# A change to a kernel

A Trainium2 kernel in raw Bass. Each change is traced through the code before it is run; then its result is given, and at the end why.

## The inputs

From the reference program:

~~~python
kernel_name = 'mk_recurrent_d2_jaxref_r8_a2fcf8'
~~~

The reference program's inputs, by name, type and shape:

~~~text
L0_attn_x: float32 [1, 2048, 256]
L0_attn_gamma: float32 [256]
L0_attn_Wq: float32 [256, 2048]
L0_attn_Wkv: float32 [256, 256]
L0_attn_Wo: float32 [2048, 256]
L0_ffn_gate_W_packed: int32 [2048, 128]
L0_ffn_gate_scales: float32 [2048, 8]
L0_ffn_up_W_packed: int32 [2048, 128]
L0_ffn_up_scales: float32 [2048, 8]
L0_ffn_down_W_packed: int32 [256, 1024]
L0_ffn_down_scales: float32 [256, 64]
L1_attn_Wq: float32 [256, 256]
L1_attn_bq: float32 [256]
L1_attn_Wk: float32 [256, 256]
L1_attn_bk: float32 [256]
L1_attn_Wv: float32 [256, 256]
L1_attn_bv: float32 [256]
L1_attn_Wo: float32 [256, 256]
L1_attn_bo: float32 [256]
L1_ffn_router_weight: float32 [256, 64]
L1_ffn_gate_proj: float32 [64, 256, 96]
L1_ffn_up_proj: float32 [64, 256, 96]
L1_ffn_down_proj: float32 [64, 96, 256]
~~~

## The kernel

This version passes the check below. Parts that the changes do not touch are left out, as marked.

~~~python
import math
from contextlib import ExitStack
import numpy as np
import concourse.bass as bass
from concourse import mybir
F32 = mybir.dt.float32
# ... lines 7 to 12 stand in the diff
AX = mybir.AxisListType
P = 128
N = 2048
D = 256
NT = N // P
KT = D // P
CH = 512
NC = N // CH
TPC = CH // P
EPS = 1e-5
HEADS = 16
DH = 128
HD = D // HEADS
# ... lines 26 to 29 left out
NBLK = 16
E, I, TOPK = 64, 96, 8
CAP = 2 * (512 * TOPK) // E
NEG = -3.0e38
HALVES = [(0, 0), (1, 0), (0, 1)]
KTHALVES = [(k, ab) for k in range(KT) for ab in HALVES]
WO_SCALE, O_SCALE = 64.0, 1 / 8
PSCALE = 1024.0
WSCALE = 64.0
class Tally:
    def __init__(self, sem):
        self.sem = sem
        self.n = 0
    def need(self, eng, k=1):
        self.n += k
        eng.wait_ge(self.sem, self.n)
    def give_back(self, eng):
        if self.n:
            eng.sem_inc(self.sem, -self.n)
        self.n = 0
class Chain:
    def __init__(self, eng, sem):
        self.eng = eng
        self.t = Tally(sem)
    def __call__(self, ins):
        ins.then_inc(self.t.sem, 1)
# ... lines 56 to 60 left out
def setup_phase(nc, io, mem):
    with ExitStack() as ctx:
        sb = lambda n, s, d=F32: ctx.enter_context(nc.sbuf_tensor(n, s, d))
        ps = lambda n, s, d=F32: ctx.enter_context(nc.psum_tensor(n, s, d))
        sem = lambda n: ctx.enter_context(nc.semaphore(n))
# ... lines 66 to 74 left out
        ra = sb("rope_a0", [P, CH])
        rb = sb("rope_b0", [P, CH])
        xT = [sb(f"xT0{part}", [P, KT, N], F16) for part in range(2)]
        cos, sin = sb("cosT", [P, N]), sb("sinT", [P, N])
# ... lines 79 to 82 left out
        VP = [ps(f"VP{i}", [P, CH]) for i in range(2)]
        x_in = [sem(f"x_in{i}") for i in range(2)]
        const_in = sem("const_in")
        wide_in, wide_free, x_out = [sem(f"wide_in{i}") for i in range(2)], sem("wide_free"), sem("x_out")
        pool0, wide_done = sem("pool0"), sem("wide_done")
        dve0, stat_ready, rstd_ready = sem("dve0"), sem("stat_ready"), sem("rstd_ready")
        xn_ready, xg_ready = sem("xn_ready"), sem("xg_ready")
        turned, t_out, x_high, x_low = sem("turned0"), sem("t_out0"), sem("x_high"), sem("x_low")
        k_done, k_free, v_done, v_high, v_out = (sem(n) for n in ("k_done", "k_free", "v_done", "v_high", "v_out"))
# ... lines 92 to 94 left out
        def _(sp):
# ... lines 96 to 102 left out
            sp.dma_start(cos[:], io["cos"]).then_inc(const_in, 16)
            sp.dma_start(sin[:], io["sin"]).then_inc(const_in, 16)
            sp.dma_start(wkv[:], io["Wkv"].rearrange("(k p) n -> p k n", p=P)).then_inc(const_in, 16)
            def load_wide(n):
# ... lines 107 to 112 left out
                else:
                    rows = slice(4 * DH * (n - 4), 4 * DH * (n - 3))
                    sp.dma_start(wide[:, n % 2].rearrange("p k n -> p (k n)").rearrange("p (h c) -> p h c", h=4),
                                 io["Wo"][rows, :].rearrange("(h d) c -> d h c", d=DH)).then_inc(wide_in[n % 2], 16)
# ... lines 117 to 125 left out
        def _(pool):
            pool.memset(mhalf[:], -0.5).then_inc(pool0, 1)
            own = Chain(pool, wide_done)
            def reciprocal_root(k):
                pool.wait_ge(stat_ready, NT * (k + 1))
                pool.tensor_scalar(rstd[:, k, :], mv[:, k, :, 1], EPS, None, ALU.add).then_inc(pool0, 1)
                pool.wait_ge(pool0, k + 2)
                pool.tensor_tensor(rstd[:, k, :], rstd[:, k, :], mhalf[:], ALU.pow).then_inc(rstd_ready, 1)
            def split_wide(n):
                src = wide[:, n % 2]
                if n < 4:
                    pool.wait_ge(wide_in[n % 2], 4 * 16 * (n // 2 + 1))
                    high, low = (w[:, :, CH * n:CH * (n + 1)] for w in mem.wq)
                else:
                    pool.wait_ge(wide_in[n % 2], 2 * 4 * 16 + 16 * (n // 2 - 1))
                    own(pool.tensor_scalar(src, src, WO_SCALE, None, ALU.mult))
                    src = src.rearrange("p k n -> p (k n)").rearrange("p (h c) -> p h c", h=4)
                    high, low = (w[:, 4 * (n - 4):4 * (n - 3), :] for w in mem.wo)
# ... lines 144 to 149 stand in the diff
            reciprocal_root(1)
            for n in range(4, 8):
                split_wide(n)
        @block.vector
        def _(v):
            own = Chain(v, dve0)
            for k, src, dst, ready in ((0, mem.x, xn, xn_ready), (1, xn, xg, xg_ready)):
                for t in range(NT):
                    if k == 0 and t in (0, TPC):
                        v.wait_ge(x_in[t // TPC], 16 if t == 0 else 16 * (NC - 1))
                    ins = v.bn_stats(st[:, k, t, :], src[:, t, :])
                    ins.then_inc(dve0, 1)
                    own.t.n += 1
                    if k == 1 and t % 2:
# ... lines 164 to 166 left out
                        now = slice(P * (t - 1), P * (t + 1))
# ... lines 168 to 183 left out
                for t in range(NT):
                    v.tensor_scalar(dst[:, t, :], src[:, t, :], mv[:, k, t, 0:1], rstd[:, k, t:t + 1],
                                    ALU.subtract, ALU.mult).then_inc(ready, 1)
                v.wait_ge(ready, NT)
            for n in range(NT // 2, NT):
# ... lines 189 to 191 left out
                now = slice(P * t, P * (t + 2))
# ... lines 193 to 196 left out
            def finish_keys(i):
                cs = slice(CH * i, CH * (i + 1))
                v.wait_ge(k_done, i + 1)
                v.tensor_tensor(ra[:], KP[i % 2][:], cos[:, cs], ALU.mult).then_inc(dve0, 1)
                v.tensor_tensor(rb[0:64], KP[i % 2][64:P], sin[64:P, cs], ALU.mult).then_inc(dve0, 1)
                own.t.n += 2
                own(v.tensor_tensor(rb[64:P], KP[i % 2][0:64], sin[0:64, cs], ALU.mult))
                own(v.tensor_tensor(ra[:], ra[:], rb[:], ALU.add))
                own(v.tensor_scalar(ra[:], ra[:], float(DH) ** -0.5, None, ALU.mult))
                own(v.tensor_copy(mem.kT[0][:, cs], ra[:]))
                v.tensor_tensor(mem.kT[1][:, cs], ra[:], mem.kT[0][:, cs], ALU.subtract).then_inc(k_free, 1)
                v.wait_ge(k_free, i + 1)
# ... lines 209 to 216 stand in the diff
        def _(pe):
            pe.wait_ge(const_in, 7 * 16)
            n = 0
            for k, src, ready in ((0, xn, xn_ready), (1, xg, xg_ready)):
                for t in range(NT):
                    pe.wait_ge(ready, t + 1)
                    if n % 2 == 0 and n >= 8:
                        if n < NT + 8:
# ... lines 225 to 241 left out
            def values(i):
                if i >= 2:
                    pe.wait_ge(v_out, i - 1)
# ... lines 245 to 253 left out
        def _(act):
            act.wait_ge(const_in, 7 * 16)
            for n in range(2 * NT // 2):
                k, t = n // (NT // 2), 2 * n % NT
                act.wait_ge(turned, n + 1)
                tp = TP[n % 4][:].rearrange("p (a k) c -> p k a c", a=2)
                dst = (xT, mem.gxT)[k][0][:, :, P * t:P * (t + 2)].rearrange("p k (a c) -> p k a c", a=2)
                for j in range(KT):
                    if k == 0:
                        ins = act.copy(dst[:, j], tp[:, j])
                    else:
                        ins = act.activation(dst[:, j], tp[:, j], ACT.Copy, scale=gam[:, j:j + 1])
# ... lines 266 to 325 stand in the diff
                USES.append(("piece", (u, p)))
            if u in ASK:
                USES.append(("ask", ASK[u]))
        USE = {x: n for n, x in enumerate(USES)}
        def slot_free(pe, n):
            if n < NS:
                return
            kind, what = USES[n - NS]
            if kind == "piece":
# ... lines 335 to 390 stand in the diff
        def _(pool):
            own = Chain(pool, s["pool"])
            def rotate(i, r):
# ... lines 394 to 431 stand in the diff
                pool.sem_inc(s["unpacked"], 1)
            for r in range(4):
                rotate(0, r)
            for i in range(NT):
# ... lines 436 to 443 stand in the diff
                n = USE["ask", (i, half)]
                t = TILES[i]
                slot_free(pe, n)
                for h in range(8):
                    at = P * (8 * half + h)
                    for m, (j, (a, b)) in enumerate(KTHALVES):
                        ins = pe.matmul(S[n % NS][:, P * h:P * (h + 1)], mem.wq[a][:, j, at:at + P],
                                        mem.gxT[b][:, j, P * t:P * (t + 1)], start=(m == 0), stop=(m == len(KTHALVES) - 1))
                ins.then_inc(s["q_done"], 1)
            def scores(u, p):
# ... lines 454 to 456 left out
                if h % 4 == 0 and p == 0:
                    pe.wait_ge(s["q_ready"], 4 * i + h // 4 + 1)
                slot_free(pe, n)
                p0, p1 = pieces(u)[p]
                for k0 in range(p0, p1, CH):
                    k1 = min(p1, k0 + CH)
                    diagonal = k1 == P * (t + 1)
                    for m, (a, b) in enumerate(HALVES):
                        ins = pe.matmul(S[n % NS][:, k0 - p0:k1 - p0], qT[i % 2][a][:, P * h:P * (h + 1)], mem.kT[b][:, k0:k1],
                                        start=(m == 0), stop=(m == len(HALVES) - 1 and not diagonal))
                    if diagonal:
# ... lines 468 to 492 stand in the diff
                if k < len(UNITS):
                    for p in range(len(pieces(k))):
# ... lines 495 to 505 stand in the diff
            def row_max(u, p):
                p0, p1 = pieces(u)[p]
                n = USE["piece", (u, p)]
                src = S[n % NS][:, 0:p1 - p0]
                v.wait_ge(s["scores_done"], NUMBER[u, p] + 1)
                r = u % 4
                if not large(u):
                    v.tensor_reduce(negmax[:, r:r + 1], src, AX.X, ALU.max, negate=True).then_inc(s["negmax_ready"], 1)
                    return
                own(v.tensor_reduce(piecemax[:, r, p:p + 1], src, AX.X, ALU.max))
# ... lines 516 to 564 stand in the diff
                    fields(FIELDS[k])
        @block.scalar
        def _(act):
            def exponent(u, p):
                n = NUMBER[u, p]
                p0, p1 = pieces(u)[p]
                if p == 0:
                    act.wait_ge(s["negmax_ready"], u + 1)
# ... lines 573 to 594 stand in the diff
            def take_queries(i, half):
                n = USE["ask", (i, half)]
                act.wait_ge(s["q_done"], 2 * i + half + 1)
                if 2 * i + half > 0:
                    act.wait_ge(s["qraw_free"], 2 * i + half)
                act.copy(qraw[:], S[n % NS][:]).then_inc(s["qraw_in"], 1)
# ... lines 601 to 623 stand in the diff
        sb = lambda n, s, d=F32: ctx.enter_context(nc.sbuf_tensor(n, s, d))
        ps = lambda n, s, d=F32: ctx.enter_context(nc.psum_tensor(n, s, d))
        sem = lambda n: ctx.enter_context(nc.semaphore("m0_" + n))
        sq = sb("sq", [P, 2, CH])
        th = sb("th", [P, 2, CH])
        hid = sb("hid", [P, 2, CH])
        hid_part = [sb(f"hid_part{i}", [P, 4, CH], F16) for i in range(2)]
        thf = sb("thf", [P, TPC, D])
        xT = [sb(f"xT{part}", [P, KT, N + CH], F16) for part in range(2)]
# ... lines 633 to 638 left out
        s = {n: sem(n) for n in names.split()}
# ... lines 640 to 657 left out
        def _(pe):
# ... lines 659 to 673 left out
            def down(b):
                jt, nib = b // 2, b % 2
# ... lines 676 to 678 left out
                for q in range(TPC):
                    for n, (x, y) in enumerate(HALVES):
                        ins = pe.matmul(F[:, q, :], hid_part[x][:, b % 4, P * q:P * (q + 1)],
                                        mem.W[nib][y][:, 2, 2 * P * jt:2 * P * (jt + 1)],
                                        start=(b == 0 and q % 2 == 0 and n == 0), stop=(b == NBLK - 1 and n == 2),
                                        skip_group_check=True)
# ... lines 685 to 690 left out
            with pe.Fori(0, NC) as c4:
                for b in range(NBLK):
                    if b == NBLK - 2:
                        pe.wait_ge(s["xt_rest"], 2 * 16)
                    later = bank_of(b + 2) == bank_of(b)
# ... lines 696 to 703 left out
        def _(act):
            t_ = {n: Tally(s[n]) for n in "gate_act poly hid_ready f_done thf_free".split()}
            with act.Fori(0, NC) as c4:
                def square(b):
                    t_["gate_act"].need(act)
                    act.activation(sq[:, b % 2, :], G[bank_of(b)][:], ACT.Square, scale=1 / WSCALE).then_inc(s["squared"], 1)
                square(0)
                for b in range(NBLK):
                    t_["poly"].need(act)
                    act.activation(th[:, b % 2, :], sq[:, b % 2, :], ACT.Tanh, scale=0.7978845608028654 / WSCALE).then_inc(s["tanhed"], 1)
# ... lines 714 to 716 left out
                    act.copy(hid_part[0][:, b % 4, :], hid[:, b % 2, :]).then_inc(s["hid_high"], 1)
                t_["thf_free"].need(act)
                t_["f_done"].need(act)
                act.activation(thf[:], F[:], ACT.Tanh, scale=0.5 / WSCALE).then_inc(s["f_tanhed"], 1)
# ... lines 721 to 723 left out
        def _(v):
            own = Chain(v, s["dve"])
            t_ = {n: Tally(s[n]) for n in "gate_dve squared tanhed hid_high f_tanhed".split()}
            v.sem_inc(s["f_free"], 1)
            with v.Fori(0, NC) as c4:
                def low(b):
# ... lines 730 to 754 left out
        def _(pool):
# ... lines 756 to 765 left out
            with pool.Fori(0, NC) as c4:
                now = bass.ds(c4 * TPC, TPC)
# ... lines 768 to 773 left out
def project1_phase(nc, io, mem, l1):
    with ExitStack() as ctx:
        sb = lambda n, s, d=F32: ctx.enter_context(nc.sbuf_tensor(n, s, d))
        ps = lambda n, s, d=F32: ctx.enter_context(nc.psum_tensor(n, s, d))
        sem = lambda n: ctx.enter_context(nc.semaphore("p1_" + n))
# ... lines 779 to 789 left out
        mask, seen = sb("mask1", [P, NT, E], BF16), sb("seen", [P, NT, E], BF16)
        before, ones = sb("before", [P, P], BF16), sb("ones_bf", [P, P], BF16)
# ... lines 792 to 799 left out
        VP = ps("VQ", [P, D])
# ... lines 801 to 825 left out
        def _(pool):
# ... lines 827 to 838 left out
            def low(n):
# ... lines 840 to 886 left out
        def _(act):
            for n in range(NT // 2):
                act.wait_ge(s["turned"], n + 1)
                tp = TP[n % 2][:].rearrange("p (a k) c -> p k a c", a=2)
                dst = mem.xT[:, :, 2 * P * n:2 * P * (n + 1)].rearrange("p k (a c) -> p k a c", a=2)
# ... lines 892 to 900 left out
            for n in range(2 * KT * NC):
# ... lines 902 to 905 left out
                bias, scale = ((bqs, float(HD) ** -0.5), (bk, 1.0))[a]
                act.activation(qf[:, n % 4, :], MP[n % 3][:], ACT.Identity, bias=bias[:, m:m + 1], scale=scale)
                act.activation(part_of(n, 0), MP[n % 3][:], ACT.Identity,
                               bias=bias[:, m:m + 1], scale=scale).then_inc(s["p_out"], 1)
# ... lines 910 to 974 left out
def layer1_stream(nc, io, mem, l1):
    with ExitStack() as ctx:
        sb = lambda n, s, d=F32: ctx.enter_context(nc.sbuf_tensor("s_" + n, s, d))
        ps = lambda n, s, d=F32: ctx.enter_context(nc.psum_tensor("s_" + n, s, d))
        sem = lambda n: ctx.enter_context(nc.semaphore("s1_" + n))
        NQ, NE, EP = 4, 3, 2
        ks = [sb(f"ks{i}", [P, 4, N], BF16) for i in range(2)]
        qs = [sb(f"qs{i}", [P, 4, CH], BF16) for i in range(NQ)]
        PT = sb("PT1", [P, 2, 4, CH])
        oT = sb("oT1", [P, CH])
# ... lines 985 to 988 left out
        rinv = sb("rinv1", [P, 4, 4])
        rows = sb("rows", [P, NE, EP, D])
# ... lines 991 to 993 left out
        th, hid = sb("the", [I, EP, P]), sb("hide", [I, EP, P])
        res = sb("res", [P, 2, EP, D])
        wo, bo = sb("wo1", [P, KT, D]), sb("bo", [P, D])
# ... lines 997 to 999 left out
        got = mem.xT[:].rearrange("p k (b c) -> p k b c", c=D)
        ST = [ps(f"ST{i}", [P, 2, CH]) for i in range(2)]
        MX = [ps(f"MX{i}", [P, CH]) for i in range(2)]
        O = ps("O1", [P, CH])
        TR = ps("TR", [P, CH])
# ... lines 1005 to 1012 left out
        CHUNKS = [(g, c) for g in range(4) for c in range(NC)]
        UNITS = [(j, kb) for j, (g, c) in enumerate(CHUNKS) for kb in range(4 * c + 4)]
# ... lines 1015 to 1135 left out
        def _(pe):
# ... lines 1137 to 1233 left out
            def project(n):
                if n == 0:
                    pe.wait_ge(s["wo_in"], 2 * 16)
                t_["cT_ready"].need(pe)
                t_["tr_free"].need(pe)
                for a in range(2):
                    for k in range(KT):
                        ins = pe.matmul(TR[:, D * a:D * (a + 1)], cT[:, n % 2, 2 * P * k + P * a:2 * P * k + P * (a + 1)], wo[:, k, :],
                                        start=(k == 0), stop=(k == KT - 1))
                ins.then_inc(s["y_done"], 1)
# ... lines 1244 to 1253 left out
            for u, (j, kb) in enumerate(UNITS):
                now = maxes_at(u)
# ... lines 1256 to 1338 left out
        def _(v):
# ... lines 1340 to 1363 left out
            def pass_max(j):
# ... lines 1365 to 1369 left out
                v.sem_inc(s["msb_ready"], 1)
            def finish(j):
                g, c = CHUNKS[j]
                t_["tr_done"].need(v)
                now = TR[:].rearrange("p (q h d) -> p q h d", q=4, h=4)
# ... lines 1375 to 1378 left out
                v.sem_inc(s["tr_free"], 1)
                if g == 3:
                    v.sem_inc(s["ctx_ready"], 1)
            def hidden(p):
# ... lines 1383 to 1387 left out
                v.sem_inc(s["hid_ready"], 1)
                v.sem_inc(s["tr_free"], 1)
            def combine(n):
                t, k = n // TOPK, n % TOPK
                f, w = mem.f[:, t, :], l1.weight[:, t, k:k + 1]
                if k == 0:
                    v.wait_ge(s[f"taken{t % 2}"], 16 * TOPK * (t // 2 + 1))
                    v.tensor_scalar(f, got[:, t % 2, 0], w, None, ALU.mult).then_inc(s["combined"], 1)
                else:
                    v.wait_ge(s["combined"], n)
                    v.scalar_tensor_tensor(f, got[:, t % 2, k], w, f, ALU.mult, ALU.add).then_inc(s["combined"], 1)
# ... lines 1399 to 1401 left out
            def finish_output(n):
                bias = bo[:].rearrange("p (a c) -> p a c", a=1).broadcast_to([P, 2, D])
                now = slice(2 * n, 2 * n + 2)
                t_["y_done"].need(v)
                own(v.tensor_tensor(att[:, n % 2], TR[:].rearrange("p (a c) -> p a c", a=2), bias, ALU.add))
                v.sem_inc(s["tr_free"], 1)
                own(v.scalar_tensor_tensor(gate[:, n % 2], gate[:, n % 2], 0.5, att[:, n % 2], ALU.mult, ALU.mult))
                v.tensor_tensor(mem.x[:, now, :], mem.x[:, now, :], gate[:, n % 2], ALU.add).then_inc(s["out_ready"], 1)
            for n in range(AHEAD):
                maximum(n)
            for u, (j, kb) in enumerate(UNITS):
                now = maxes_at(u)
# ... lines 1414 to 1441 left out
        sb = lambda n, s, d=F32: ctx.enter_context(nc.sbuf_tensor(n, s, d))
        mem.xT = sb("xT", [P, KT, N])
# ... lines 1444 to 1446 left out
        mem.v1 = sb("v1", [P, NT, HEADS, 32])
        mem.f = l1.xn
        mem.ctx = mem.acc
# ... lines 1450 to 1453 left out
def build(nc, io):
    mem = Memory()
    with ExitStack() as ctx:
        sb = lambda n, s, d=F32: ctx.enter_context(nc.sbuf_tensor(n, s, d))
        sem = lambda n: ctx.enter_context(nc.semaphore(n))
        dram = lambda n, s, d=F32: nc.dram_tensor(n, s, d, kind="Internal").ap()
        mem.xe = dram("xe", [E * CAP, D])
        mem.ye = dram("ye", [E * CAP, D])
        mem.qd = dram("qd", [3, D, N], BF16)
        mem.kd = dram("kd", [3, D, N], BF16)
        mem.md = dram("md", [4 * NC, 48, P], BF16)
        mem.xe_zeroed = sem("xe_zeroed")
        mem.x = sb("x", [P, NT, D])
        mem.acc = sb("acc", [P, NT, D])
        mem.ident = sb("ident", [P, P])
        mem.ident_bf = sb("ident_bf", [P, P], BF16)
        mem.mask_bf = sb("mask_bf", [P, P], BF16)
        mem.maskT_bf = sb("maskT_bf", [P, P], BF16)
        mem.xTd = dram("xTd", [2, P, KT, N], F16)
        mem.accd = dram("accd", [P, NT, D])
        with ExitStack() as layer0:
            with ExitStack() as attn0:
# ... lines 1476 to 1482 stand in the diff
                mem.W = [[layer0.enter_context(nc.sbuf_tensor(f"W{i}{part}", [P, 3, N], F16, side="right")) for part in range(2)]
                         for i in range(2)]
                attention0_phase(nc, io, mem)
            mlp0_phase(nc, io, mem)
        layer1(nc, io, mem)
def constants():
    inv = (1.0 / 10000.0 ** (np.arange(0, DH, 2, dtype=np.float32) / np.float32(DH))).astype(np.float32)
    freqs = (np.arange(N, dtype=np.float32)[:, None] * inv[None, :]).astype(np.float32).T
    cos, sin = np.cos(freqs).astype(np.float32), np.sin(freqs).astype(np.float32)
    slopes = (np.float32(2.0 ** (-8.0 / HEADS)) ** np.arange(1, HEADS + 1, dtype=np.float32)).astype(np.float32)
# ... lines 1493 to 1513 left out
def layouts(a):
# ... lines 1515 to 1522 left out
    scales = [gate_like(a["L0_ffn_gate_scales"]), gate_like(a["L0_ffn_up_scales"]),
# ... lines 1524 to 1539 left out
    arrays, io = {}, {}
    for name, a in {**layouts({k: np.asarray(v) for k, v in inputs.items()}), **constants()}.items():
        arrays["in_" + name] = a
        io[name] = nc.dram_tensor("in_" + name, a.shape, mybir.dt.from_np(a.dtype), kind="ExternalInput").ap()
# ... lines 1544 to 1547 left out
~~~

## The check

Each version is built for the chip and then run in the instruction-level simulator with its race detector on. The run must end, and the outputs must be finite and agree with the reference within bounds. A version can fail by a data race, a semaphore race, a deadlock, NaN or inf, wrong values, a read of memory that it has not written, or a refusal by the build. The simulator fills memory that was never written with NaN and refuses most reads of bytes that still belong to an earlier tile.

## Change 1, to the kernel above

~~~diff
--- before.py
+++ after.py
@@ -7,6 +7,7 @@
 BF16 = mybir.dt.bfloat16
 F16 = mybir.dt.float16
 I32 = mybir.dt.int32
+U16 = mybir.dt.uint16
 U32 = mybir.dt.uint32
 ALU = mybir.AluOpType
 ACT = mybir.ActivationFunctionType
@@ -144,6 +145,7 @@
                 own(pool.tensor_copy(high, src))
                 own(pool.tensor_tensor(low, src, high, ALU.subtract))
                 pool.sem_inc(wide_free, 1)
+            own(pool.memset(mem.v[0][:, :, DH:DH + 1], 1 / (PSCALE * O_SCALE)))
             reciprocal_root(0)
             for n in range(4):
                 split_wide(n)
@@ -209,8 +211,8 @@
             def finish_values(i):
                 v.wait_ge(v_high, i + 1)
                 rows = slice(4 * i, 4 * i + 4)
-                v.tensor_tensor(mem.v[1][:, rows, :], VP[i % 2][:].rearrange("p (a c) -> p a c", a=4),
-                                mem.v[0][:, rows, :], ALU.subtract).then_inc(v_out, 1)
+                v.tensor_tensor(mem.v[1][:, rows, 0:DH], VP[i % 2][:].rearrange("p (a c) -> p a c", a=4),
+                                mem.v[0][:, rows, 0:DH], ALU.subtract).then_inc(v_out, 1)
             for what, i in ORDER:
                 finish_keys(i) if what == "k" else finish_values(i)
         @block.tensor
@@ -266,60 +268,64 @@
                 ins.then_inc(x_high, 1)
             for i in range(NC):
                 act.wait_ge(v_done, i + 1)
-                act.copy(mem.v[0][:, 4 * i:4 * i + 4, :], VP[i % 2][:].rearrange("p (a c) -> p a c", a=4)).then_inc(v_high, 1)
+                act.copy(mem.v[0][:, 4 * i:4 * i + 4, 0:DH], VP[i % 2][:].rearrange("p (a c) -> p a c", a=4)).then_inc(v_high, 1)
 def attention0_phase(nc, io, mem):
     with ExitStack() as ctx:
         sb = lambda n, s, d=F32: ctx.enter_context(nc.sbuf_tensor("a_" + n, s, d))
         ps = lambda n, s, d=F32: ctx.enter_context(nc.psum_tensor("a_" + n, s, d))
         sem = lambda n: ctx.enter_context(nc.semaphore("a0_" + n))
         HALF = N // 2
-        HB = HALF // P
-        NS, NP, NR, NPT = 3, 3, 4, 6
+        NS, NP, NR, NPT, NO = 3, 3, 5, 6, 3
+        OW = DH + 1
         room = [x[:].rearrange("p t c -> p (t c)").bitcast(F16) for x in (mem.x, mem.acc)]
-        extra = sb("PT", [P, 2, 2, HALF], F16)
-        PT = [[room[0][:, (2 * i + a) * HALF:(2 * i + a + 1) * HALF] if i < 4 else extra[:, i - 4, a] for a in range(2)]
-              for i in range(NPT)]
-        PT = [[x.rearrange("p (b q) -> p b q", q=P) for x in pair] for pair in PT]
+        extra = sb("PT", [P, 2, 2 * HALF], F16)
+        PT = [room[0][:, 2 * HALF * i:2 * HALF * (i + 1)] if i < 4 else extra[:, i - 4] for i in range(NPT)]
+        PT = [x.rearrange("p (b q) -> p b q", q=P) for x in PT]
         qT = [[room[1][:, (2 * i + a) * N:(2 * i + a + 1) * N] for a in range(2)] for i in range(2)]
         probs = sb("probs", [P, NP, HALF])
-        rows = [sb(f"rows{a}", [P, NR, HALF], F16) for a in range(2)]
-        oT = [sb(f"oT{a}", [P, 2, P], F16) for a in range(2)]
+        rows = sb("rows", [P, NR, 2 * HALF], F16)
+        orow = sb("orow", [P, 2, 4 * DH], F16)
+        oT = sb("oT", [P, 3, 4, P], F16)
         piecemax = sb("piecemax", [P, 4, 2])
-        negmax, total, rinv = sb("negmax", [P, 4]), sb("total", [P, 4]), sb("rinv", [P, 4])
-        rowsum = sb("rowsum", [P, 4, 2])
-        qraw = sb("qraw", [P, HALF])
-        ra, rb = sb("ra", [P, CH]), sb("rb", [P, CH])
-        cos, sin = sb("cos", [P, 2, P]), sb("sin", [P, 2, P])
+        negmax, rinv = sb("negmax", [P, 4]), sb("rinv", [P, 4])
+        qraw, qswap = sb("qraw", [P, HALF]), sb("qswap", [P, HALF])
+        cos, sin = sb("cos", [P, P]), sb("sin", [P, P])
         ybuf = sb("ybuf", [P, D])
         raw = sb("raw", [P, 3, P], I32)
-        scl = sb("scl", [P, 2, 3, P])
-        mag, sgn = sb("mag", [P, 2, 3, P], I32), sb("sgn", [P, 2, 3, P], I32)
+        scl = sb("scl", [P, 3, P])
+        sign = sb("sign", [P, 3, P], U16)
+        bits = sb("bits", [P, 2, 3, P], U16)
         val = sb("val", [P, 3, P])
-        val2, sgf = (x[:, 0:3 * P].rearrange("p (m n) -> p m n", m=3) for x in (ra, rb))
         S = [ps(f"S{i}", [P, HALF]) for i in range(NS)]
         O = ps("O", [P, CH])
         Y = ps("Y", [P, CH])
-        names = ("scores_done negmax_ready probs_done rinv_ready rows_high rows_low o_done oT_high oT_ready y_step y_done "
-                 "y_free q_done qraw_in qraw_free q_ready rope_in0 rope_in1 rope_done raw_in raw_free scl_in0 scl_in1 fields_ready unpacked "
-                 "acc_out dve act pool")
-        s = {n: sem(n) for n in names.split() + [f"pt_in{i}" for i in range(NPT)]}
+        names = ("scores_done negmax_ready probs_done rows_high rows_low o_done rinv_ready o_high o_low y_step "
+                 "y_free q_done qraw_in qraw_free q_ready rope_in rope_done raw_in scl_in fields_ready "
+                 "unpacked acc_out dve pool swap_in")
+        s = {n: sem(n) for n in names.split() + [f"pt_in{i}" for i in range(NPT)] + [f"ot_in{i}" for i in range(3)]}
         block = ctx.enter_context(nc.Block())
         TILES = list(range(NT - 1, -1, -1))
         UNITS = [(i, h) for i in range(NT) for h in range(HEADS)]
+        def columns(u):
+            return P * (TILES[UNITS[u][0]] + 1)
         def pieces(u):
-            nk = P * (TILES[UNITS[u][0]] + 1)
-            return [(k0, min(nk, k0 + HALF)) for k0 in range(0, nk, HALF)]
+            return [(k0, min(columns(u), k0 + HALF)) for k0 in range(0, columns(u), HALF)]
         PIECES = [(u, p) for u in range(len(UNITS)) for p in range(len(pieces(u)))]
         NUMBER = {x: n for n, x in enumerate(PIECES)}
         def large(u):
             return len(pieces(u)) == 2
         def lag(u):
+            return 3 if large(u) else 4 if columns(u) > CH else 5
+        def later(u):
             return 3 if large(u) else 4
-        DUE = {}
+        WEIGH, PROJECT = {}, {}
         for u in range(len(UNITS)):
-            DUE.setdefault(u + lag(u), []).append(u)
-        STEPS = len(UNITS) + lag(len(UNITS) - 1) + 1
-        ASK = {(i - 1) * HEADS + 4 * half: (i, half) for i in range(1, NT) for half in range(2)}
+            WEIGH.setdefault(u + lag(u), []).append(u)
+            if u % 2:
+                PROJECT.setdefault(u + lag(u) + later(u), []).append(u // 2)
+        STEPS = max(PROJECT) + 1
+        ASK = {(i - 1) * HEADS + 6 * half: (i, half) for i in range(1, NT) for half in range(2)}
+        FIELDS = {b * HEADS + 10 + 2 * a: 2 * b + a for b in range(NBLK) for a in range(2)}
         USES = [("ask", (0, 0)), ("ask", (0, 1))]
         for u in range(len(UNITS)):
             for p in range(len(pieces(u))):
@@ -335,56 +341,64 @@
                 pe.wait_ge(s["probs_done"], NUMBER[what] + 1)
             else:
                 pe.wait_ge(s["qraw_in"], 2 * what[0] + what[1] + 1)
-        BLOCKS = [2] * 6 + [1] * 4 + [0] * 6
-        FIRST_BLOCK = [sum(BLOCKS[:i]) for i in range(NT)]
-        FIELDS = {}
-        for i in range(NT):
-            for n in range(BLOCKS[i]):
-                for a in range(2):
-                    FIELDS[i * HEADS + ((4, 5), (12, 13))[n][a]] = 2 * (FIRST_BLOCK[i] + n) + a
         @block.sync
         def _(sp):
             def load_rope(i):
                 t = TILES[i]
-                if i >= 2:
-                    sp.wait_ge(s["rope_done"], 4 * (i - 1))
-                for dst, src in ((cos, "cos"), (sin, "sin")):
-                    sp.dma_start(dst[:, i % 2, :], io[src][:, P * t:P * (t + 1)]).then_inc(s[f"rope_in{i % 2}"], 16)
+                now = slice(P * t, P * (t + 1))
+                if i >= 1:
+                    sp.wait_ge(s["rope_done"], 4 * i)
+                sp.dma_start(cos[:], io["cos"][:, now]).then_inc(s["rope_in"], 16)
+                for a, b in ((0, 64), (64, 0)):
+                    sp.dma_start(sin[a:a + 64, :], io["sin"][b:b + 64, now]).then_inc(s["rope_in"], 16)
+            def swap_queries(i, half):
+                sp.wait_ge(s["qraw_in"], 2 * i + half + 1)
+                for a, b in ((0, 64), (64, 0)):
+                    sp.dma_start(qswap[a:a + 64, :], qraw[b:b + 64, :]).then_inc(s["swap_in"], 16)
             def load_block(b):
                 if b >= 1:
-                    sp.wait_ge(s["raw_free"], b)
-                if b >= 2:
-                    sp.wait_ge(s["unpacked"], b - 1)
+                    sp.wait_ge(s["unpacked"], b)
                 sp.dma_start(raw[:], io["packed"][b]).then_inc(s["raw_in"], 16)
                 for a in range(8):
-                    sp.dma_start(scl[16 * a:16 * (a + 1), b % 2],
-                                 io["scales"][b, a:a + 1].broadcast_to([16, 3, P])).then_inc(s[f"scl_in{b % 2}"], 16)
-            def turn(u, p, a):
+                    sp.dma_start(scl[16 * a:16 * (a + 1)],
+                                 io["scales"][b, a:a + 1].broadcast_to([16, 3, P])).then_inc(s["scl_in"], 16)
+            def turn(u, p):
                 n = NUMBER[u, p]
                 k0, k1 = pieces(u)[p]
                 if n >= NPT:
                     sp.wait_ge(s["o_done"], PIECES[n - NPT][0] + 1)
-                sp.wait_ge(s["rows_low" if a else "rows_high"], n + 1)
-                sp.dma_start_transpose(PT[n % NPT][a][:, 0:(k1 - k0) // P, :],
-                                       rows[a][:, n % NR, 0:k1 - k0]).then_inc(s[f"pt_in{n % NPT}"], 16)
+                sp.wait_ge(s["rows_low"], n + 1)
+                sp.dma_start_transpose(PT[n % NPT][:, 0:2 * (k1 - k0) // P, :],
+                                       rows[:, n % NR, 0:2 * (k1 - k0)]).then_inc(s[f"pt_in{n % NPT}"], 16)
+            def turn_output(g):
+                if g >= 3:
+                    sp.wait_ge(s["y_step"], g - 2)
+                sp.wait_ge(s["o_low"], 2 * g + 2)
+                sp.dma_start_transpose(oT[:, g % 3], orow[:, g % 2]).then_inc(s[f"ot_in{g % 3}"], 16)
             def store_tile(i):
                 sp.wait_ge(s["y_free"], i + 1)
                 sp.dma_start(mem.accd[:, TILES[i], :], ybuf[:]).then_inc(s["acc_out"], 16)
             load_rope(0)
             load_block(0)
+            swap_queries(0, 0)
+            swap_queries(0, 1)
+            load_rope(1)
             for k in range(STEPS):
+                if k - 1 in ASK:
+                    swap_queries(*ASK[k - 1])
+                for w in WEIGH.get(k - 1, []):
+                    if w % 2:
+                        turn_output(w // 2)
                 if 1 <= k <= len(UNITS):
-                    for a in range(2):
-                        for p in range(len(pieces(k - 1))):
-                            turn(k - 1, p, a)
-                if k < len(UNITS) and UNITS[k][1] == 0 and UNITS[k][0] + 1 < NT:
-                    load_rope(UNITS[k][0] + 1)
-                if k - 1 in FIELDS and FIELDS[k - 1] % 2 and FIELDS[k - 1] // 2 + 1 < NBLK:
-                    load_block(FIELDS[k - 1] // 2 + 1)
-                if k >= 1:
-                    for w in DUE.get(k - 2, []):
-                        if UNITS[w][1] == HEADS - 1:
-                            store_tile(UNITS[w][0])
+                    for p in range(len(pieces(k - 1))):
+                        turn(k - 1, p)
+                if k < len(UNITS) and UNITS[k][1] == 12 and UNITS[k][0] + 2 < NT:
+                    load_rope(UNITS[k][0] + 2)
+                if k < len(UNITS) and UNITS[k][1] == 4 and UNITS[k][0] > 0:
+                    load_block(UNITS[k][0])
+                for g in PROJECT.get(k - 1, []):
+                    if 2 * g % HEADS == HEADS - 2:
+                        store_tile(2 * g // HEADS)
             store_tile(NT - 1)
             sp.wait_ge(s["acc_out"], 16 * NT)
         @block.gpsimd
@@ -394,38 +408,31 @@
                 half = r // 2
                 slot = i % 2
                 if r == 0:
-                    pool.wait_ge(s[f"rope_in{i % 2}"], 32 * (i // 2 + 1))
+                    pool.wait_ge(s["rope_in"], 3 * 16 * (i + 1))
                     if i >= 2:
                         pool.wait_ge(s["scores_done"], NUMBER[(i - 1) * HEADS, 0])
                 if r % 2 == 0:
                     pool.wait_ge(s["qraw_in"], 2 * i + half + 1)
-                raws = qraw[:, CH * (r % 2):CH * (r % 2 + 1)].rearrange("p (h n) -> p h n", n=P)
-                c, sn = (x[:, slot, :].rearrange("p (a n) -> p a n", a=1) for x in (cos, sin))
-                a3, b3 = (x[:].rearrange("p (h n) -> p h n", n=P) for x in (ra, rb))
-                own(pool.tensor_tensor(a3, raws, c.broadcast_to([P, 4, P]), ALU.mult))
-                own(pool.tensor_tensor(b3[0:64], raws[64:P], sn[64:P].broadcast_to([64, 4, P]), ALU.mult))
-                own(pool.tensor_tensor(b3[64:P], raws[0:64], sn[0:64].broadcast_to([64, 4, P]), ALU.mult))
+                    pool.wait_ge(s["swap_in"], 2 * 16 * (2 * i + half + 1))
+                here = slice(CH * (r % 2), CH * (r % 2 + 1))
+                straight, crossed = (x[:, here] for x in (qraw, qswap))
+                for x, y in ((straight, cos), (crossed, sin)):
+                    x3 = x.rearrange("p (h n) -> p h n", n=P)
+                    own(pool.tensor_tensor(x3, x3, y[:].rearrange("p (a n) -> p a n", a=1).broadcast_to([P, 4, P]), ALU.mult))
+                own(pool.tensor_tensor(straight, straight, crossed, ALU.add))
+                high, low = (qT[slot][a][:, CH * r:CH * (r + 1)] for a in range(2))
+                own(pool.tensor_copy(high, straight))
+                own(pool.tensor_tensor(low, straight, high, ALU.subtract))
                 if r % 2:
                     pool.sem_inc(s["qraw_free"], 1)
-                own(pool.tensor_tensor(ra[:], ra[:], rb[:], ALU.add))
-                high, low = (qT[slot][a][:, CH * r:CH * (r + 1)] for a in range(2))
-                own(pool.tensor_copy(high, ra[:]))
-                own(pool.tensor_tensor(low, ra[:], high, ALU.subtract))
                 pool.sem_inc(s["q_ready"], 1)
                 pool.sem_inc(s["rope_done"], 1)
             def unpack(b):
-                pool.wait_ge(s[f"scl_in{b % 2}"], 8 * 16 * (b // 2 + 1))
+                pool.wait_ge(s["scl_in"], 8 * 16 * (b + 1))
+                own(pool.tensor_scalar(scl[:], scl[:], WSCALE * 2.0 ** 14, None, ALU.mult))
                 for nib in range(2):
                     pool.wait_ge(s["fields_ready"], 2 * b + nib + 1)
-                    own(pool.tensor_scalar(val[:], mag[:, nib], 4.0, None, ALU.max))
-                    own(pool.tensor_scalar(val2, mag[:, nib], 6.0, 2.0, ALU.max, ALU.mult))
-                    own(pool.tensor_scalar(sgf, mag[:, nib], 0.0, None, ALU.add))
-                    own(pool.tensor_tensor(val[:], val[:], sgf, ALU.add))
-                    own(pool.tensor_tensor(val[:], val[:], val2, ALU.add))
-                    own(pool.tensor_scalar(sgf, sgn[:, nib], -0.125 * WSCALE, 0.5 * WSCALE, ALU.mult, ALU.add))
-                    own(pool.tensor_tensor(sgf, sgf, scl[:, b % 2], ALU.mult))
-                    own(pool.tensor_scalar(val2, val[:], -16.0, None, ALU.add))
-                    own(pool.tensor_tensor(val[:], val2, sgf, ALU.mult))
+                    own(pool.tensor_tensor(val[:], bits[:, nib].bitcast(F16), scl[:], ALU.mult))
                     high, low = (mem.W[nib][part][:, :, P * b:P * (b + 1)] for part in range(2))
                     own(pool.tensor_copy(high, val[:]))
                     own(pool.tensor_tensor(low, val[:], high, ALU.subtract))
@@ -436,8 +443,7 @@
                 if i + 1 < NT:
                     for r in range(4):
                         rotate(i + 1, r)
-                for b in range(FIRST_BLOCK[i], FIRST_BLOCK[i] + BLOCKS[i]):
-                    unpack(b)
+                unpack(i)
         @block.tensor
         def _(pe):
             def ask(i, half):
@@ -468,25 +474,33 @@
                         ins = pe.matmul(S[n % NS][:, k1 - P - p0:k1 - p0], mem.ident_bf[:], mem.mask_bf[:], start=False, stop=True)
                 ins.then_inc(s["scores_done"], 1)
             def weigh(u):
-                last = len(pieces(u)) - 1
+                if u >= NO:
+                    pe.wait_ge(s["o_low"], u - NO + 1)
+                last = columns(u) // P - 1
+                at = OW * (u % NO)
                 for p, (p0, p1) in enumerate(pieces(u)):
                     n = NUMBER[u, p]
-                    pe.wait_ge(s[f"pt_in{n % NPT}"], 32 * (n // NPT + 1))
-                    for b in range(p0 // P, p1 // P):
+                    pe.wait_ge(s[f"pt_in{n % NPT}"], 16 * (n // NPT + 1))
+                    nb = (p1 - p0) // P
+                    for b in range(nb):
+                        g = p0 // P + b
                         for m, (x, y) in enumerate(HALVES):
-                            ins = pe.matmul(O[:, 0:P], mem.v[x][:, b, :], PT[n % NPT][y][:, b - p0 // P, :],
-                                            start=(b == 0 and m == 0), stop=(P * (b + 1) == pieces(u)[last][1] and m == len(HALVES) - 1))
+                            w = DH if x else OW
+                            ins = pe.matmul(O[:, at:at + w], PT[n % NPT][:, y * nb + b, :], mem.v[x][:, g, 0:w],
+                                            start=(g == 0 and m == 0), stop=(g == last and m == len(HALVES) - 1),
+                                            skip_group_check=True)
                 ins.then_inc(s["o_done"], 1)
-            def out_proj(u):
-                i, h = UNITS[u]
-                pe.wait_ge(s["oT_ready"], u + 1)
+            def project(g):
+                i, h = divmod(2 * g, HEADS)
+                pe.wait_ge(s[f"ot_in{g % 3}"], 16 * (g // 3 + 1))
                 if h == 0 and i > 0:
                     pe.wait_ge(s["y_free"], i)
-                for m, (a, b) in enumerate(HALVES):
-                    ins = pe.matmul(Y[:, 0:D], oT[a][:, u % 2, :], mem.wo[b][:, h, :],
-                                    start=(h == 0 and m == 0), stop=(h == HEADS - 1 and m == len(HALVES) - 1))
-                if h == HEADS - 1:
-                    ins.then_inc(s["y_done"], 1)
+                for e in range(2):
+                    for m, (a, b) in enumerate(HALVES):
+                        ins = pe.matmul(Y[:, 0:D], oT[:, g % 3, 2 * e + a, :], mem.wo[b][:, h + e, :],
+                                        start=(h == 0 and e == 0 and m == 0),
+                                        stop=(h == HEADS - 2 and e == 1 and m == len(HALVES) - 1))
+                ins.then_inc(s["y_step"], 1)
             ask(0, 0)
             ask(0, 1)
             for k in range(STEPS):
@@ -495,11 +509,10 @@
                         scores(k, p)
                     if k in ASK:
                         ask(*ASK[k])
-                for w in DUE.get(k, []):
-                    if w > 0:
-                        out_proj(w - 1)
+                for g in PROJECT.get(k, []):
+                    project(g)
+                for w in WEIGH.get(k, []):
                     weigh(w)
-            out_proj(len(UNITS) - 1)
         @block.vector
         def _(v):
             own = Chain(v, s["dve"])
@@ -516,49 +529,44 @@
                 if p == 1:
                     v.tensor_reduce(negmax[:, r:r + 1], piecemax[:, r, :], AX.X, ALU.max, negate=True).then_inc(s["negmax_ready"], 1)
             def invert(u):
-                r = u % 4
-                v.wait_ge(s["probs_done"], NUMBER[u, len(pieces(u)) - 1] + 1)
-                if large(u):
-                    own(v.tensor_scalar(total[:, r:r + 1], rowsum[:, r, 0:1], rowsum[:, r, 1:2], 1 / PSCALE, ALU.add, ALU.mult))
-                else:
-                    own(v.tensor_scalar(total[:, r:r + 1], rowsum[:, r, 0:1], 1 / PSCALE, None, ALU.mult))
-                own(v.reciprocal(rinv[:, r:r + 1], total[:, r:r + 1]))
-                v.sem_inc(s["rinv_ready"], 1)
+                v.wait_ge(s["o_done"], u + 1)
+                if u >= 4:
+                    v.wait_ge(s["o_high"], u - 3)
+                at = OW * (u % NO) + DH
+                v.reciprocal(rinv[:, u % 4:u % 4 + 1], O[:, at:at + 1]).then_inc(s["rinv_ready"], 1)
             def rows_low(u, p):
                 n = NUMBER[u, p]
                 p0, p1 = pieces(u)[p]
+                w = p1 - p0
                 v.wait_ge(s["rows_high"], n + 1)
-                if n >= NR:
-                    v.wait_ge(s[f"pt_in{(n - NR) % NPT}"], 32 * ((n - NR) // NPT + 1))
-                v.scalar_tensor_tensor(rows[1][:, n % NR, 0:p1 - p0], probs[:, n % NP, 0:p1 - p0], rinv[:, u % 4:u % 4 + 1],
-                                       rows[0][:, n % NR, 0:p1 - p0], ALU.mult, ALU.subtract).then_inc(s["rows_low"], 1)
+                v.tensor_tensor(rows[:, n % NR, w:2 * w], probs[:, n % NP, 0:w], rows[:, n % NR, 0:w],
+                                ALU.subtract).then_inc(s["rows_low"], 1)
             def output_low(u):
-                v.wait_ge(s["oT_high"], u + 1)
-                v.scalar_tensor_tensor(oT[1][:, u % 2, :], O[:, 0:P], O_SCALE, oT[0][:, u % 2, :], ALU.mult,
-                                       ALU.subtract).then_inc(s["oT_ready"], 1)
+                g, e = divmod(u, 2)
+                at = OW * (u % NO)
+                v.wait_ge(s["o_high"], u + 1)
+                high, low = (orow[:, g % 2, DH * (2 * e + a):DH * (2 * e + a + 1)] for a in range(2))
+                v.scalar_tensor_tensor(low, O[:, at:at + DH], rinv[:, u % 4:u % 4 + 1], high, ALU.mult,
+                                       ALU.subtract).then_inc(s["o_low"], 1)
             def fields(f):
                 b, nib = f // 2, f % 2
                 if nib == 0:
                     v.wait_ge(s["raw_in"], 16 * (b + 1))
                     if b > 0:
                         v.wait_ge(s["unpacked"], b)
-                for field, mask in ((mag, 7), (sgn, 8)):
-                    own(v.tensor_scalar(field[:, nib], raw[:], 4 * nib, mask, ALU.logical_shift_right, ALU.bitwise_and))
+                own(v.tensor_scalar(sign[:], raw[:], 12 - 4 * nib, 0x8000, ALU.logical_shift_left, ALU.bitwise_and))
+                own(v.tensor_scalar(bits[:, nib], raw[:], 9 - 4 * nib, 0x0E00, ALU.logical_shift_left, ALU.bitwise_and))
+                own(v.tensor_tensor(bits[:, nib], sign[:], bits[:, nib], ALU.add))
                 v.sem_inc(s["fields_ready"], 1)
-                if nib:
-                    v.sem_inc(s["raw_free"], 1)
             for k in range(STEPS):
-                for w in DUE.get(k - 1, []):
-                    output_low(w)
-                before = k >= 1 and k - 1 < len(UNITS)
-                if before and large(k - 1):
-                    invert(k - 1)
+                for w in WEIGH.get(k - 1, []):
+                    invert(w)
                 if k < len(UNITS):
                     for p in range(len(pieces(k))):
                         row_max(k, p)
-                if before and not large(k - 1):
-                    invert(k - 1)
-                if before:
+                for w in WEIGH.get(k - 1, []):
+                    output_low(w)
+                if 1 <= k <= len(UNITS):
                     for p in range(len(pieces(k - 1))):
                         rows_low(k - 1, p)
                 if k in FIELDS:
@@ -573,22 +581,24 @@
                 if n >= NP:
                     act.wait_ge(s["rows_low"], n - NP + 1)
                 act.activation(probs[:, n % NP, 0:p1 - p0], S[USE["piece", (u, p)] % NS][:, 0:p1 - p0], ACT.Exp,
-                               bias=negmax[:, u % 4:u % 4 + 1], accum_out=rowsum[:, u % 4, p:p + 1]).then_inc(s["probs_done"], 1)
+                               bias=negmax[:, u % 4:u % 4 + 1]).then_inc(s["probs_done"], 1)
             def rows_high(u, p):
                 n = NUMBER[u, p]
                 p0, p1 = pieces(u)[p]
-                if p == 0:
-                    act.wait_ge(s["rinv_ready"], u + 1)
+                act.wait_ge(s["probs_done"], n + 1)
                 if n >= NR:
-                    act.wait_ge(s[f"pt_in{(n - NR) % NPT}"], 32 * ((n - NR) // NPT + 1))
-                act.activation(rows[0][:, n % NR, 0:p1 - p0], probs[:, n % NP, 0:p1 - p0], ACT.Copy,
-                               scale=rinv[:, u % 4:u % 4 + 1]).then_inc(s["rows_high"], 1)
+                    act.wait_ge(s[f"pt_in{(n - NR) % NPT}"], 16 * ((n - NR) // NPT + 1))
+                act.copy(rows[:, n % NR, 0:p1 - p0], probs[:, n % NP, 0:p1 - p0]).then_inc(s["rows_high"], 1)
             def output_high(u):
-                i, h = UNITS[u]
-                act.wait_ge(s["o_done"], u + 1)
-                act.activation(oT[0][:, u % 2, :], O[:, 0:P], ACT.Copy, scale=O_SCALE).then_inc(s["oT_high"], 1)
+                g, e = divmod(u, 2)
+                act.wait_ge(s["rinv_ready"], u + 1)
+                if g >= 2 and e == 0:
+                    act.wait_ge(s[f"ot_in{(g - 2) % 3}"], 16 * ((g - 2) // 3 + 1))
+                at = OW * (u % NO)
+                act.activation(orow[:, g % 2, 2 * DH * e:2 * DH * e + DH], O[:, at:at + DH], ACT.Copy,
+                               scale=rinv[:, u % 4:u % 4 + 1]).then_inc(s["o_high"], 1)
             def take_tile(i):
-                act.wait_ge(s["y_done"], i + 1)
+                act.wait_ge(s["y_step"], HEADS // 2 * (i + 1))
                 if i > 0:
                     act.wait_ge(s["acc_out"], 16 * i)
                 act.copy(ybuf[:], Y[:, 0:D]).then_inc(s["y_free"], 1)
@@ -601,23 +611,19 @@
             take_queries(0, 0)
             take_queries(0, 1)
             for k in range(STEPS):
-                for w in DUE.get(k - 1, []):
+                for w in WEIGH.get(k - 1, []):
                     output_high(w)
-                for w in DUE.get(k - 2, []):
-                    if UNITS[w][1] == HEADS - 1:
-                        take_tile(UNITS[w][0])
-                before = k >= 1 and k - 1 < len(UNITS)
-                if before and large(k - 1):
-                    for p in range(len(pieces(k - 1))):
-                        rows_high(k - 1, p)
                 if k < len(UNITS):
                     for p in range(len(pieces(k))):
                         exponent(k, p)
                     if k in ASK:
                         take_queries(*ASK[k])
-                if before and not large(k - 1):
-                    for p in range(len(pieces(k - 1))):
-                        rows_high(k - 1, p)
+                for g in PROJECT.get(k - 1, []):
+                    if 2 * g % HEADS == HEADS - 2:
+                        take_tile(2 * g // HEADS)
+                if k < len(UNITS):
+                    for p in range(len(pieces(k))):
+                        rows_high(k, p)
             take_tile(NT - 1)
 def mlp0_phase(nc, io, mem):
     with ExitStack() as ctx:
@@ -1476,7 +1482,7 @@
                 sba = lambda n, s, d=F32: attn0.enter_context(nc.sbuf_tensor(n, s, d))
                 mem.gxT = [sba(f"gxT{i}", [P, KT, N], F16) for i in range(2)]
                 mem.kT = [sba(f"k_part{i}", [P, N], F16) for i in range(2)]
-                mem.v = [sba(f"v_part{i}", [P, NT, DH], F16) for i in range(2)]
+                mem.v = [sba(f"v_part{i}", [P, NT, DH + 4], F16) for i in range(2)]
                 mem.wq = [sba(f"wq_part{i}", [P, KT, HEADS * DH], F16) for i in range(2)]
                 mem.wo = [sba(f"wo_part{i}", [P, HEADS, D], F16) for i in range(2)]
                 setup_phase(nc, io, mem)
~~~

### Trace

1. The diff in order.
   - `U16` is added.
   - Setup: a Pool memset of column DH of `mem.v[0]`. `finish_values` and the ACT copy now write 0:DH. `mem.v` rows grow to DH + 4.
   - Attention buffers: `PT` and `rows` hold high and low together. `orow`, `qswap`, `sign` and `bits` are new, `oT` has three slots, and `NR` is 5. `ra`, `rb`, `mag`, `sgn`, `total` and `rowsum` go.
   - Semaphores: `rope_in`, `scl_in`, `swap_in`, `o_high`, `o_low` and `ot_in0..2` are new.
   - Schedule: `WEIGH`, `PROJECT`, `ASK` at 6*half, `FIELDS` at 10 and 12.
   - Each queue: swaps and output transposes on SP, rotation and FP4 decoding on Pool, row-major O and pairwise `project` on PE, `invert` from O on DVE, unscaled `rows_high` on ACT.

2. Space, in bytes per partition.
   - `x` and `acc` 32768, the identities and masks 1280, `gxT` 16384, `kT` 8192, `v` 2·16·132·2 = 8448, `wq` 16384, `wo` 16384, `W` 49152: 148992.
   - Phase: PT 8192, probs 12288, rows 20480, orow 2048, oT 3072, small ones 64, qraw and qswap 8192, cos and sin 1024, ybuf 1024, raw 1536, scl 1536, sign 768, bits 1536, val 1536: 63296.
   - The total is 212288. The Trainium skill's page on SBUF gives about 208 KiB usable. It fits with about 500 bytes to spare. PSUM is 6 + 1 + 1 = 8 banks.

3. The ones column. `memset(mem.v[0][:, :, DH:DH + 1], 1 / (PSCALE * O_SCALE))` writes 1/128, exact in fp16. ACT writes 0:DH, so the bytes are disjoint. `w = DH if x else OW` never reads column DH of `v[1]` or the padding. HALVES gives (0,0) and (0,1) with the column, so the sum covers high plus low. `rinv` is 128/sum, and O·rinv is 128·attention. The old code had 1024·attention/8, the same. The scale closes.

4. Layout. `rows[n%NR]` holds high at 0:w and low at w:2w. The transpose puts high in blocks 0..nb-1 and low in nb..2nb-1, which `y * nb + b` reads. With w = 1024, 16 blocks fill 2048 columns, and four slots fill the 8192 fp16 of `mem.x`. `orow` block 2e+a becomes `oT[:, g%3, 2e+a]`, d by q, the operand `wo[:, h+e]` needs. It closes.

5. FP4 decoding. Nibble 0: bit 3 << 12 lands on bit 15, bits 0..2 << 9 on bits 9..11; nibble 1 shifts by 8 and 5. As fp16 this is e2m1·2^-14, code 1 being the subnormal 2^-15. `scl` is multiplied by `WSCALE * 2.0 ** 14`. Code 7 gives 6·WSCALE; the old formula gives (7+14+7-16)/2 = 6. The u16 add reaches at most 36352, exact in fp32. The int32 input narrows to u16 after the AND, with values at most 0x8000; the low 16 bits hold it.

6. Single-buffered `raw` and `scl`. `load_block(b)` waits `unpacked` >= b, raised after both nibbles were read. `scl_in` reaches 128(b+1) only with all eight transfers. `fields` for nibble 0 waits `unpacked` >= b before overwriting `bits`. For b = 1, the load is at SP step 20, after fields at steps 10 and 12. No cycle.

7. Rotation. ACT fills `qraw`; SP waits `qraw_in`, then sends two swaps. Pool waits `swap_in` >= 32(2i+half+1) before multiplying `qraw` in place. `qraw_free` now follows the last read of `straight`, `high` and `crossed`. The next ACT write waits for it, and the next swap waits for that write. Sin is loaded with halves crossed, matching the old products. `load_rope(1)` waits `rope_done` >= 4, which needs from SP only `load_rope(0)` and the two swaps, all issued before it. `load_rope(i+2)` at step 16i+12 needs rotate(i+1), whose asks are at 16i and 16i+6.

8. Piece slots. `exponent` waits `rows_low` >= n-2, freeing `probs[n%3]`. `rows_high` waits for the transpose of n-5, and `rows_low` waits `rows_high`, so the missing second wait is covered. PT slot n%6 waits `o_done` of piece n-6. With large units that is unit u-3, weighed at PE step u, while the turn is at SP step u+1. `negmax` slot u%4: scores(u) waited `probs_done` three uses back, which covers unit u-4.

9. Deadlock in the middle, large unit k. PE scores(k,1) needs probs of (k-1,0). ACT exponent(k-1,1) needs rows_low(k-2,0), at DVE step k-1, after `output_low(k-5)`. That needs `output_high(k-5)`, first on ACT at step k-1, and `invert`, first on DVE. `rows_high(k,1)` needs turn(k-2,0), at SP step k-1. Every wait points earlier.

10. Output slots. `turn_output(g)` waits `y_step` >= g-2. `project(g-3)` comes earlier on PE: for large u = 2g+1, step u against SP step u+4. `output_high` waits the transpose of g-2 before reusing `orow`. `rinv[u%4]` is covered by `o_high` >= u-3, and by weigh(u) having waited `o_low` >= u-2. The last weigh is step 260, the last project 264, STEPS 265; `take_tile(NT-1)` and `store_tile(NT-1)` after the loops match.

11. The O bank. Slots are at columns 0, 129 and 258, ending at 387, all in one bank. `start` of unit u clears the bits of the bank, but groups are issued whole, one after another, so no open group loses its bits.

12. Is a bank shared between engines at once? weigh(u+1) waits only `o_low` >= u-1. DVE `output_low(u)` and ACT `output_high(u)` may still read slot u%3 while PE writes the next slot. The bytes differ, so no byte is raced: slot u%3 returns to PE at u+3 after `o_low` >= u+1. The Trainium skill's page on PSUM says that different columns of one bank and quadrant still collide on hardware. Nothing in the printed waits prevents this. Whether the check's detector works by bytes or by banks is not settled by the code, so this stays an open risk.

13. Weighing. Bytes, counts, values and space all close. Nothing fails on every schedule under byte ordering. The riskiest access is PE's write of O beside the readers of the two other slots. Its bytes are closed by `pe.wait_ge(s["o_low"], u - NO + 1)`, its bank is not. A pass is forecast, with a PSUM bank conflict as the main alternative, ahead of the thin space margin.

Verdict before the run: it passes the check (chance of passing: 64 in 100).

### Result

The version was refused by the build.

~~~text
AssertionError: tensor_scalar: the bit-vector op pair op0=logical_shift_left, op1=bitwise_and needs in0 and out of the same dtype, got in0 dt.int32 and out dt.uint16 (the compiler back end: "TSP bitVec op cannot do cast, so input/output dtype must match")
  line 1491, in build: attention0_phase(nc, io, mem)
  line 516, in attention0_phase: @block.vector
  line 573, in _: fields(FIELDS[k])
  line 557, in fields: own(v.tensor_scalar(sign[:], raw[:], 12 - 4 * nib, 0x8000, ALU.logical_shift_left, ALU.bitwise_and))
~~~

## Trying a fix

The build refuses the first `tensor_scalar` of `fields`, at line 557, reached from line 573: the pair `logical_shift_left`, `bitwise_and` is a bit-vector pair and may not cast, yet `raw` is `I32` and `sign` is `U16`. The next line, from `raw` into the `U16` tensor `bits`, has the same fault. The change's narrow outputs set it off; the old `mag` and `sgn` were `I32` like `raw`. Step 5 took the narrowing for granted. A repair must give input and output one dtype. `I32` outputs would cost 768 bytes for `sign` alone, over the about 500 spare by step 2. Only bits 0 to 7 of each word are used, so the low 16-bit half of each `raw` word, read in place as `U16`, suffices and needs no space.

~~~diff
--- before.py
+++ after.py
@@ -555,6 +555,8 @@
                     if b > 0:
                         v.wait_ge(s["unpacked"], b)
-                own(v.tensor_scalar(sign[:], raw[:], 12 - 4 * nib, 0x8000, ALU.logical_shift_left, ALU.bitwise_and))
-                own(v.tensor_scalar(bits[:, nib], raw[:], 9 - 4 * nib, 0x0E00, ALU.logical_shift_left, ALU.bitwise_and))
+                halves = raw[:].rearrange("p m n -> p (m n)").bitcast(U16).rearrange("p (m n w) -> p m n w", m=3, w=2)
+                word = halves[:, :, :, 0]
+                own(v.tensor_scalar(sign[:], word, 12 - 4 * nib, 0x8000, ALU.logical_shift_left, ALU.bitwise_and))
+                own(v.tensor_scalar(bits[:, nib], word, 9 - 4 * nib, 0x0E00, ALU.logical_shift_left, ALU.bitwise_and))
                 own(v.tensor_tensor(bits[:, nib], sign[:], bits[:, nib], ALU.add))
                 v.sem_inc(s["fields_ready"], 1)
~~~

Both bit-vector lines now have `U16` on each side. Index 0 of each pair is the low half, shape `[P, 3, P]` with step 2; bits shifted past bit 15 are masked or dropped, so both nibbles keep their codes. No buffer, wait or count changes. The later add has three `U16` operands and stays exact. What remains is the view being refused, and faults that the early refusal hid, chiefly the shared `O` bank of step 12 and the numeric bounds. Chance of passing: 66 in 100.

The patched version failed with a data race.

~~~text
PsumBankConflict: PSUM bank conflict (core 0): PE WRITE(a_O) and the earlier DVE READ(a_O) both use PSUM bank 6, partitions 0-31, and nothing orders them: the earlier instruction is DVE instruction #184 and engine PE is only synchronized with DVE instructions through #181. Two engines may not access one 2048-byte PSUM bank within the same 32-partition quadrant at the same time, reads included and whether or not their bytes overlap (here partitions 0-127 on DVE and 0-127 on PE): the bank is one single-ported RAM per partition and the hardware does not arbitrate. On trn2 the NEFF runs to completion and NRT reports TRAINIUM_NC_ERROR_TYPE_PSUM_COLLISION (NRT_EXEC_COMPLETED_WITH_ERR, code 1004), a colliding read can return corrupted data and a colliding Activation or DVE write is mostly dropped; measured for every pairing of a PE write, an Activation read or write and a DVE read or write in one block, clean across quadrants and across banks. Order the two with a semaphore wait, or put them on different banks. (neuron-cc's scheduler fences such pairs, in a pass concourse does not run; Tile
~~~

### A second try, on top of the first

The first fault is gone: the build accepts both shifts, and one it hid now shows, the risk that step 12 left open. PE writes `a_O`, bank 6, while nothing orders it after DVE instruction #184, a read of that bank; PE knows of DVE only through #181. The message is cut after "Tile". `weigh` waits `o_low` only for u - NO + 1, and not at all for the first three units, so it protects its own slot while `invert`, `output_high` and `output_low` of the previous unit may still read another. The three slots lie in one bank, and a conflict goes by bank and quadrant. PSUM has no bank left for separate slots. `weigh(u)` therefore has to wait for `o_low` of every earlier unit; that count also follows the ACT read and `invert`.

~~~diff
--- before.py
+++ after.py
@@ -475,6 +475,6 @@
                 ins.then_inc(s["scores_done"], 1)
             def weigh(u):
-                if u >= NO:
-                    pe.wait_ge(s["o_low"], u - NO + 1)
+                if u > 0:
+                    pe.wait_ge(s["o_low"], u)
                 last = columns(u) // P - 1
                 at = OW * (u % NO)
~~~

Use of `O` becomes a chain: weigh, `invert`, `output_high`, `output_low`, next weigh. Lags never shrink, so each step weighs at most one unit, and `output_low(u - 1)` stands at DVE step k or earlier when `weigh(u)` is at PE step k. Its `row_max(k)` needs scores that PE issued before that weigh, so no cycle is found. `Y` and `S` keep their waits. The new risk is a missed deadlock; the old one is values never yet compared. Chance of passing: 77 in 100.

The patched version passed the check.

The run confirms both repairs together; the wait on `o_low` was never run without the half-word view, and the patched version was not run on a chip. The patch cures the faults. With the three slots of `O` in one bank, the wait adds no more order than the readers need. It gives up the overlap that the slots were meant to allow: PE no longer writes one slot while another is read, so the rotation by `u % NO` now buys nothing.

## Why change 1 failed

A Vector shift-and-mask pair moves raw bits and cannot cast, so its input and output need one dtype. The message states the rule; the Trainium skill's page on DVE scalar operands and raw-bit mode agrees that the stream converters pass raw bits. Before the change `mag` and `sgn` were `I32`, like `raw`.

The second fault goes by another rule, which its message states: two engines need an order on a bank and quadrant even where their bytes differ. Before the change one `O` region served every unit, and `out_proj(w - 1)` stood before `weigh(w)` on PE. Its wait for `oT_ready` put each write of `O` after the reads of the previous unit.

On a chip. The build refuses this version, so no program exists and nothing reaches a chip.

The trace in hindsight. The forecast was wrong. Step 5 went wrong with "The int32 input narrows to u16 after the AND, with values at most 0x8000". It checked the decoded values and assumed that the output write of a shift-and-mask pair may change dtype. The printed declarations of `raw` and `sign`, and the removed `I32` ones of `mag` and `sgn`, were enough to question that. The numbers in step 5 (36352, and 6 for code 7) are right.

Step 12 found a real second hazard, units sharing one `O` bank, but left open whether the check covers it. The build stopped first; once the dtypes matched, the next run showed that the check goes by bank. In the patched version `pe.wait_ge(s["o_low"], u)` holds each weigh until the previous unit's readers have finished.

To carry over. When a change gives a Vector shift or bitwise `tensor_scalar` a new input or output buffer, compare the declared dtypes of in0 and out before checking the bit arithmetic, since a bit-vector pair cannot cast. When it splits a PSUM bank into slots, order the engines by bank and 32-partition quadrant, not by slot.
